# A change to a kernel

A Trainium2 kernel in raw Bass. Each change is traced through the code before it is run; then its result is given, and at the end why.

## The inputs

From the reference program:

~~~python
kernel_name = 'mk_gps_d1_gnn_r8_e12f5e'
~~~

The reference program's inputs, by name, type and shape:

~~~text
x: float32 [1250, 512]
src: int32 [41250]
dst: int32 [41250]
L0_gnn_W_self: float32 [512, 512]
L0_gnn_W_neigh: float32 [512, 512]
L0_gnn_b: float32 [512]
L0_mix_W_qkv: float32 [1536, 512]
L0_mix_b_qkv: float32 [1536]
L0_mix_W_out: float32 [512, 512]
L0_mix_b_out: float32 [512]
L0_ffn_router_w1: float32 [128, 512]
L0_ffn_router_b1: float32 [128]
L0_ffn_router_w2: float32 [8, 128]
L0_ffn_router_b2: float32 [8]
L0_ffn_norm_s_w: float32 [512]
L0_ffn_norm_s_b: float32 [512]
L0_ffn_norm_t_w: float32 [512]
L0_ffn_norm_t_b: float32 [512]
L0_ffn_sp_in_w: float32 [4, 1536, 512]
L0_ffn_sp_in_b: float32 [4, 1536]
L0_ffn_sp_out_w: float32 [4, 512, 512]
L0_ffn_sp_out_b: float32 [4, 512]
L0_ffn_tq_w: float32 [4, 512, 512]
L0_ffn_tq_b: float32 [4, 512]
L0_ffn_tk_w: float32 [4, 512, 512]
L0_ffn_tk_b: float32 [4, 512]
L0_ffn_tv_w: float32 [4, 512, 512]
L0_ffn_tv_b: float32 [4, 512]
L0_ffn_tp_w: float32 [4, 512, 512]
L0_ffn_tp_b: float32 [4, 512]
L0_ffn_cross_in_w: float32 [1536, 512]
L0_ffn_cross_in_b: float32 [1536]
L0_ffn_cross_out_w: float32 [512, 512]
L0_ffn_cross_out_b: float32 [512]
L0_ffn_norm_mlp_w: float32 [512]
L0_ffn_norm_mlp_b: float32 [512]
L0_ffn_mlp_w1: float32 [2048, 512]
L0_ffn_mlp_b1: float32 [2048]
L0_ffn_mlp_w2: float32 [512, 2048]
L0_ffn_mlp_b2: float32 [512]
~~~

## The kernel

This version passes the check below. Parts that the changes do not touch are left out, as marked.

~~~python
import numpy as np
from contextlib import ExitStack
import concourse.bass as bass
from concourse import mybir
F32 = mybir.dt.float32
F32R = mybir.dt.float32r
F16 = mybir.dt.float16
BF16 = mybir.dt.bfloat16
I32 = mybir.dt.int32
ACT = mybir.ActivationFunctionType
ALU = mybir.AluOpType
AX = mybir.AxisListType
NODES, D, HEADS, EXPERTS = 1250, 512, 8, 4
HD = D // HEADS
SCALE = HD ** -0.5
TOK = 125
NT = NODES // TOK
FB = D // 128
NP = 418
TP = 3 * NP
EDGES = 2 * 20000 + NODES
# ... lines 22 to 39 left out
W_GNN, W_MIX, W_MIXO, W_ATT = 0, 8, 20, 24
# ... lines 41 to 50 left out
NO = {name: k for k, name in enumerate(ORDER)}
W_MLP = len(ORDER)
MLP_ORDER = [("up", 0), ("up", 1), ("down", 0), ("up", 2), ("down", 1), ("up", 3), ("down", 2), ("down", 3)]
MLP_BLOCKS = [(kind, i, r) for kind, i in MLP_ORDER for r in range(4)]
def block_no(kind, i, r):
    return MLP_BLOCKS.index((kind, i, r))
PROBS, PT = 8, 4
ROUTE_STEPS = 10
EDGE_KEYS, EDGE_INSIDE, EDGE_BOUNDS, EDGE_DONE = 9, 21, 25, 28
AGG_OF, AGG_BANK = [0, 2, 3, 4], [0, 0, 3, 0]
OUT_BANK = 4
# ... lines 62 to 71 stand in the diff
        elif count == 2:
            sizes = [width // 2 // 2 * 2, width - width // 2 // 2 * 2]
        else:
            sizes = [width]
        pieces = [(2 * ((at + j) % 2), sum(sizes[:j]), sizes[j]) for j in range(count)]
        plan.append((width, pieces))
# ... lines 78 to 102 stand in the diff
        if n == 1:
            after += [("f", x) for x in range(FB + 1)]
        after += tile_pieces(n + 1, (0, 1))
    def turned(m):
# ... lines 107 to 117 stand in the diff
                if after and (after[0][0] != "s" or at >= last_batch(n, 7)):
# ... lines 119 to 133 stand in the diff
        if n == 8:
# ... lines 135 to 205 stand in the diff
        def sem(name):
            return ctx.enter_context(nc.semaphore(name))
        place = {"end": -(-nc.sbuf_base // 64) * 64}
        def sb(name, shape, dt, pos=None):
            pos = place["end"] if pos is None else pos
            size = 2 if dt in (F16, BF16) else 4
            for s in shape[1:]:
                size *= s
            place["end"] = pos + -(-size // 64) * 64
            assert place["end"] <= nc.sbuf_usable_end, name
            return nc.alloc_sbuf_tensor_at(name, shape, dt, offset=pos)
# ... lines 217 to 229 left out
        xa_at = place["end"]
        xa_hi = sb("xa_hi", [128, FB, TP], F32R)
        xa_lo = sb("xa_lo", [128, FB, TP], F32R)
        xb_at = place["end"]
        xb_hi = sb("xb_hi", [128, FB, TP], F32R)
        xb_lo = sb("xb_lo", [128, FB, TP], F32R)
        feat_at = place["end"]
        feat = sb("feat", [128, FB, TP], F32)
        work_at = place["end"]
        tok_a = sb("tok_a", [TOK, NT, D], F32, work_at)
        tok_b_at = place["end"]
# ... lines 241 to 263 left out
        assert place["end"] <= feat_at
# ... lines 265 to 268 left out
        assert place["end"] <= work_at
# ... lines 270 to 276 left out
        assert place["end"] <= xb_at
# ... lines 278 to 295 left out
        v_tok = sb("v_tok", [TOK, NT, 2, 128], F32R)
        probs_at = place["end"] + 64
        probs = sb("probs", [TOK, PROBS, NODES], F32, probs_at)
# ... lines 299 to 301 left out
        stats = sb("stats", [TOK, PROBS, 8], F32)
# ... lines 303 to 306 left out
        assert place["end"] <= probs_at + 4 * PROBS * NODES
# ... lines 308 to 312 left out
        assert place["end"] <= feat_at
# ... lines 314 to 319 left out
        assert place["end"] <= feat_at
        tok_x = sb("tok_x", [TOK, NT, D], F32, feat_at)
        post_at = place["end"]
# ... lines 323 to 335 left out
        assert place["end"] <= post_at + 4 * FB * TP
        hid_hi = [sb(f"hid_hi{x}", [128, FB, TP], F32R, at) for x, at in ((0, xa_at), (1, xb_at))]
        hid_lo = [sb(f"hid_lo{x}", [128, FB, TP], F32R, at + 4 * FB * TP) for x, at in ((0, xa_at), (1, xb_at))]
        down_w = lambda i: (down_hi, down_lo) if i < 3 else (last_hi, last_lo)
        ps = ctx.enter_context(nc.psum_tensor("ps", [128, 8, 512], F32))
# ... lines 341 to 410 left out
        s_score = sem("s_score")
        s_taken = sem("s_taken")
        s_rowmax = sem("s_rowmax")
        s_exp = sem("s_exp")
        s_recip = sem("s_recip")
        s_prob = sem("s_prob")
        s_pt = sem("s_pt")
        s_pt_hi = sem("s_pt_hi")
        s_pt_lo = sem("s_pt_lo")
        s_pv = sem("s_pv")
        s_o_half = sem("s_o_half")
        s_o = sem("s_o")
# ... lines 423 to 442 left out
        s_m_split = sem("s_m_split")
        s_up = sem("s_up")
        s_down = sem("s_down")
        s_gelu = sem("s_gelu")
        s_hid_hi = sem("s_hid_hi")
        s_hid = sem("s_hid")
        s_acc = sem("s_acc")
        s_out = sem("s_out")
        f32 = lambda ap: ap.bitcast(F32)
        TR1 = 12
        TR2 = TR1 + NT
# ... lines 454 to 460 stand in the diff
        def ring_of(n, m):
            return BASE_B[n] + 3 * n + 3 + m
        def plane_of(n):
            if n < 4:
                return xb_hi[:, n, :], xb_lo[:, n, :]
            if n < 8:
                return [(q_hi[:, :], q_lo[:, :]), (k_hi[:, :], k_lo[:, :]), (xc_rest[:, 0, :], xc_rest[:, 1, :]),
                        (xc_rest[:, 2, :], xc_rest[:, 3, :])][n - 4]
            return oc_hi[:, n - 8, :], oc_lo[:, n - 8, :]
        block = ctx.enter_context(nc.Block())
        @block.sync
        def _(sp):
# ... lines 473 to 477 left out
            def weights(k, source, slot=None):
                slot = k % 3 if slot is None else slot
                if not (isinstance(k, int) and k < 3):
                    sp.wait_ge(s_w_split, k - 2)
                sp.dma_start(w_raw[:, slot, :], source).then_inc(s_w_raw[slot], 16)
# ... lines 483 to 506 left out
            first = [e_sp * 16, e_tp * 16, 0]
            def attention_weights(n):
                for role, r in (("q", 1), ("k", 0), ("v", 2)):
# ... lines 510 to 517 left out
                    else:
                        weights(k, block_of(("w_sp", "w_tp", "w_cr")[n // 4], first[n // 4] + 4 * r + n % 4))
# ... lines 520 to 541 left out
            for j in range(FB):
                weights(NO["out_t", j], block_of("w_tp", first[1] + 12 + j))
# ... lines 544 to 579 left out
        def _(pool):
# ... lines 581 to 596 left out
            def split_to(k, slot, count, hi, lo):
                pool.wait_ge(s_w_raw[slot], 16 * count)
                if not isinstance(k, int):
                    carry_wait()
                pool.tensor_copy(hi, w_raw[:, slot, :]).then_inc(s_w_hi, 1)
                pool.wait_ge(s_w_hi, k + 1)
                pool.tensor_tensor(lo, w_raw[:, slot, :], f32(hi), ALU.subtract).then_inc(s_w_split, 1)
            def split(k):
                slot = k % 3
                split_to(k, slot, k // 3 + 1, w_hi[:, slot, :], w_lo[:, slot, :])
            def slot_left(k):
                role, n = next(ORDER[x] for x in range(k - 3, -1, -3) if ORDER[x][0] != "fold")
# ... lines 609 to 622 left out
            with pool.Fori(0, 4) as i:
                for r in range(3):
                    k, slot = W_MIX + 3 * i + r, (W_MIX + r) % 3
                    pool.wait_ge(s_w_used, k - 2)
                    split_to(k, slot, (W_MIX + r) // 3 + 1 + i, w_hi[:, slot, :], w_lo[:, slot, :])
# ... lines 628 to 631 left out
            pool.memset(mean_col[:, :], 1.0 / NODES).then_inc(s_const, 1)
# ... lines 633 to 647 left out
            def split_plane(n, p):
                pool.wait_ge(s_o, 10 * (n + 1))
                if n == 0:
                    pool.wait_ge(s_fold, FB + 1)
                    for x in range(2):
                        pool.wait_ge(s_fold_st[x], 32)
                if n == 4:
                    pool.wait_ge(s_score, BASE_P[8])
                if n == 6:
                    pool.wait_ge(s_pt, BASE_B[7] + last_batch(7, 7) + 1)
                if n == 8:
                    pool.wait_ge(s_v, 36)
                cols = slice(NP * p, NP * p + NP)
                hi, lo = plane_of(n)
                done = 6 * n + 2 * p
# ... lines 663 to 672 stand in the diff
                if n in CHAINED:
                    SIDE[n] += [(4, split_next, ("q", n + 1)), (6, split_next, ("k", n + 1)), (8, split_next, ("v", n + 1))]
            SIDE[1] += [(9 + j, split_fold, (j,)) for j in range(2 * FB)]
            SIDE[2] += [(9 + 3 * x + p, split_plane, (x, p)) for x in range(2) for p in range(3)]
            SIDE[3] += [(10 + p, split_plane, (2, p)) for p in range(3)]
            SIDE[4] += [(10 + p, split_plane, (3, p)) for p in range(3)]
            SIDE[7] += [(4 + 2 * j, split_next, ("out_t", j)) for j in range(3)]
            SIDE[7] += [(19, split_plane, (x, p)) for x in (4, 5, 6, 7) for p in range(3)]
            SIDE[7] += [(19, split_next, ("out_t", 3))] + [(19, split_next, (role, 8)) for role in "qkv"]
            SIDE[11] += [(4 + 2 * j, split_out, (j,)) for j in range(FB)]
            SIDE[11] += [(10 + 3 * x + p, split_plane, (8 + x, p)) for x in range(3) for p in range(3)]
            for role in "qkv":
# ... lines 685 to 691 stand in the diff
            pool.wait_ge(s_xn_back, 16)
            pool.wait_ge(s_ld_bias, 16)
            for t in range(NT):
                pool.tensor_tensor(tok_z[:, t, :], tok_z[:, t, :], bias_out[:, :], ALU.add).then_inc(s_resid, 1)
            def split_mlp(n):
                kind, i, r = MLP_BLOCKS[n]
                pool.wait_ge(s_m_raw[n % 3], 16 * (n // 3 + 1))
                if kind == "up":
                    q = 4 * i + r
                    hi, lo = w_hi[:, q % 3, :], w_lo[:, q % 3, :]
                    if q >= 3:
# ... lines 703 to 716 left out
            for m in range(12):
                t0, nt = TB[m // FB]
                span = slice(t0 * TOK, (t0 + nt) * TOK)
# ... lines 720 to 734 left out
        def _(act):
# ... lines 736 to 741 left out
            def banks_to_feature(base, targets):
                m = base
                for t0, nt in TB:
                    for f in range(FB):
                        act.wait_ge(s_tr, m + 1)
                        for x, (dst, sc, bi) in enumerate(targets):
                            o = dst[:, f, t0 * TOK:(t0 + nt) * TOK]
                            src = ps[:, 6 + m % 2, 0:nt * TOK]
                            if sc is None:
# ... lines 751 to 769 left out
            for j in range(FB):
# ... lines 771 to 773 left out
                act.activation(flat(feat[:, j, :]), wide(3 * (j % 2)), ACT.Relu, bias=vecs[:, V_GNN + j:V_GNN + j + 1])\
                    .then_inc(s_gnn, 1)
            with act.Fori(0, 4) as i:
                def mix_in(dst, bank, r, s):
                    act.wait_ge(s_w_used, W_MIX + 3 * i + (r + 1))
                    act.activation(flat(dst[:, :]), wide(bank), ACT.Identity,
# ... lines 780 to 783 left out
                act.activation(mix_k[:, 0:NODES], mix_k[:, 0:NODES], ACT.Exp, bias=small[:, 0:1],
                               accum_out=small[:, 1:2]).then_inc(s_mexp, 1)
                mix_in(mix_v, 0, 2, s_mv)
                for b, (t0, nt) in enumerate(TB):
                    act.wait_ge(s_mtr, 6 * i + (b + 1))
                    act.activation(mix_kt[:, t0:t0 + nt, :], ps[0:TOK, 6 + b % 2, 0:nt * 128]
# ... lines 790 to 803 left out
                bias, b0 = BIAS[n // 4]
                dst, p = (q_hi, k_hi)[x // 3], x % 3
                col = b0 + n % 4 + (4 if x < 3 else 0)
                if x < 3 and n >= 8:
                    act.wait_ge(s_fold_bias, 2)
                    bias, col = cq_bias, FB + n % 4
                act.activation(dst[:, NP * p:NP * p + NP], ps[:, x % 4, 0:NP], ACT.Identity, bias=bias[:, col:col + 1])\
                    .then_inc(s_unit_hi, 1)
            def fold_copy(x):
                act.wait_ge(s_fold, x + 1)
# ... lines 814 to 828 stand in the diff
                act.wait_ge(s_pv, BASE_B[n] + last_batch(n, g) + 1)
                if 10 * n + g:
                    act.wait_ge(s_o, 10 * n + g)
                act.activation(o_half[64 * h:64 * h + 64, :], ps[64 * (1 - h):64 * (1 - h) + 64, OUT_BANK, 0:2 * TOK],
                               ACT.Copy).then_inc(s_o_half, 1)
            def value_hi(n, b):
# ... lines 835 to 841 stand in the diff
                ins.then_inc(s_v_hi, 1)
            act.wait_ge(s_ld_ev, 32)
            for what, *at in SCALAR:
                if what == "u":
                    unit_hi(*at)
                if what == "f" and at[0] < FB:
                    fold_copy(*at)
                if what == "e":
                    exponent(*at)
                if what == "v":
                    value_hi(*at)
                if what == "t":
                    n, m, g, b = at
                    act.wait_ge(s_pt, BASE_B[n] + m + 1)
                    if BASE_B[n] + m >= PT:
                        act.wait_ge(s_pv, BASE_B[n] + m - PT + 1)
                    act.activation(pt_hi[:, (BASE_B[n] + m) % PT, :], ps[0:TOK, ring_bank(ring_of(n, m)), 0:4 * TOK], ACT.Copy)\
                        .then_inc(s_pt_hi, 1)
                if what == "o":
                    half_out(*at)
                if what == "j":
# ... lines 863 to 865 left out
            act.wait_ge(s_o, 10 * PASSES)
            act.wait_ge(s_v, 36)
            for p in range(3):
                act.activation(oc_hi[:, 3, NP * p:NP * p + NP], feat[:, 3, NP * p:NP * p + NP], ACT.Copy).then_inc(s_oc_hi, 1)
            def root(b):
                t0, nt = TB[b]
                act.wait_ge(s_end, 8 * b + 3)
                act.activation(end_r[:, 1, t0:t0 + nt], end_r[:, 0, t0:t0 + nt], ACT.Sqrt).then_inc(s_end_sqrt, 1)
            def bends(b):
                nt = TB[b][1]
# ... lines 876 to 896 left out
        def _(dve):
            wide = lambda b: ps[:, b:b + 3, 0:NP]
            flat = lambda ap: ap.rearrange("p (a n) -> p a n", a=3)
            dve.memset(f32(xa_hi[:, :, NODES:TP]), 0.0)
            dve.memset(f32(xa_lo[:, :, NODES:TP]), 0.0)
# ... lines 902 to 905 left out
            for half in range(2):
                s, o = slice(ROW * half, ROW * half + ROW), slice(ROW * (1 - half), ROW * (1 - half) + ROW)
                dve.tensor_copy(identb_half[s, :], ident[o, :]).then_inc(s_constv, 1)
                dve.tensor_copy(mask_half[s, :], causal_mask[o, :]).then_inc(s_constv, 1)
            def norm(n, src, dst):
# ... lines 911 to 921 left out
                dve.reciprocal(q, r).then_inc(s_ln, 1)
# ... lines 923 to 934 left out
            def banks_to_feature(base, targets):
                m = base
                for t0, nt in TB:
                    for f in range(FB):
                        dve.wait_ge(s_tr_act, m - GAP[base] + 1)
                        span = slice(t0 * TOK, (t0 + nt) * TOK)
                        src = ps[:, 6 + m % 2, 0:nt * TOK]
                        if targets[0][2] is None:
                            hi, lo = targets[0][:2]
                            dve.tensor_tensor(lo[:, f, span], src, f32(hi[:, f, span]), ALU.subtract).then_inc(s_tr_dve, 1)
                        else:
# ... lines 946 to 948 left out
                            for x, (hi, lo, sc, bi) in enumerate(targets):
# ... lines 950 to 953 left out
                            for x, (hi, lo, sc, bi) in enumerate(targets):
# ... lines 955 to 978 left out
            assert done[0] == EDGE_KEYS
# ... lines 980 to 991 left out
            assert done[0] == EDGE_INSIDE
# ... lines 993 to 998 left out
            assert done[0] == EDGE_BOUNDS
# ... lines 1000 to 1006 left out
            assert done[0] == EDGE_DONE
            dve.tensor_copy(small[:, 7:8], small[:, 5:6]).then_inc(s_hot_free, 2)
            count = dve.alloc_register("hot_count")
            dve.reg_mov(count, 0)
            def chunk_rows(w, p):
                n = dve.snap(count, min_val=0, max_val=NCH * NW)
                dve.wait_ge(s_hot_free, n + 1)
                for c in range(CH):
                    row = onehot[:, bass.ds((n % 2) * CH + c, 1), :].rearrange("p o n -> p (o n)")
                    low = low_t[:, bass.ds(p, 1), c:c + 1].rearrange("p o c -> p (o c)")
                    key = key_t[:, bass.ds(p, 1), c:c + 1].rearrange("p o c -> p (o c)")
                    dve.tensor_scalar(row[:, 0:ET], iota_h[0:ET, 0:ET], low, None, ALU.is_equal)
                    ins = dve.tensor_scalar(row[:, ET:ET + DH], iota_h[0:ET, :], win_key[0:ET, bass.ds(w, 1)], key,
                                            ALU.add, ALU.is_equal)
                ins.then_inc(s_hot, 1)
                dve.reg_add(count, count, 1)
# ... lines 1023 to 1033 left out
            dve.reciprocal(inv_deg[:, :], agg_tmp[:, :]).then_inc(s_agg_dve, 1)
# ... lines 1035 to 1044 left out
            with dve.Fori(0, 4) as i:
                dve.wait_ge(s_mk, i + 1)
                dve.tensor_reduce(small[:, 0:1], mix_k[:, 0:NODES], AX.X, ALU.max, negate=True).then_inc(s_mmax, 1)
                dve.wait_ge(s_mexp, i + 1)
                dve.reciprocal(small[:, 2:3], small[:, 1:2]).then_inc(s_mrecip, 1)
                for b, (t0, nt) in enumerate(TB):
                    dve.wait_ge(s_mtr, 6 * i + (3 + b + 1))
                    dve.tensor_copy(mix_vt[:, t0:t0 + nt, :], ps[0:TOK, 6 + (b + 1) % 2, 0:nt * 128]
# ... lines 1053 to 1055 left out
                for h in range(2):
                    s = slice(64 * h, 64 * h + 64)
# ... lines 1058 to 1062 left out
            for j in range(FB):
                dve.wait_ge(s_w_used, W_MIXO + j + 1)
                dve.scalar_tensor_tensor(flat(feat[:, j, :]), wide(3 * (j % 2)), vecs[:, V_MIXO + j:V_MIXO + j + 1],
                                         flat(feat[:, j, :]), ALU.add, ALU.add).then_inc(s_mixout, 1)
# ... lines 1067 to 1071 left out
            dve.memset(f32(xa_hi[:, :, NODES:TP]), 0.0)
            dve.memset(f32(xa_lo[:, :, NODES:TP]), 0.0)
# ... lines 1074 to 1085 left out
            dve.reciprocal(route[:, 10:11], route[:, 9:10]).then_inc(s_route, 1)
# ... lines 1087 to 1109 left out
            def unit_lo(n, x):
                dve.wait_ge(s_unit_hi, 6 * n + x + 1)
                bias, b0 = BIAS[n // 4]
                (hi, lo), p = ((q_hi, q_lo), (k_hi, k_lo))[x // 3], x % 3
                col = b0 + n % 4 + (4 if x < 3 else 0)
                if x < 3 and n >= 8:
                    bias, col = cq_bias, FB + n % 4
                cols = slice(NP * p, NP * p + NP)
                dve.scalar_tensor_tensor(lo[:, cols], ps[:, x % 4, 0:NP], bias[:, col:col + 1], f32(hi[:, cols]),
                                         ALU.add, ALU.subtract).then_inc(s_unit_lo, 1)
            def fold_bias():
                dve.wait_ge(s_fold, FB + 1)
                dve.tensor_reduce(cq_bias[:, 0:FB], ps[:, (6 + FB) % 4, 0:2 * FB].rearrange("p (j x) -> p j x", x=2),
                                  AX.X, ALU.add).then_inc(s_fold_bias, 1)
# ... lines 1124 to 1156 stand in the diff
                dve.wait_ge(s_v_hi, 3 * n + b + 1)
                src = ps[0:TOK, ring_bank(ring_of(n, b - 3)), 0:nt * 128].rearrange("p (t d) -> p t d", d=128)
                for h in range(2):
                    s, o = slice(64 * h, 64 * h + 64), slice(64 * (1 - h), 64 * (1 - h) + 64)
                    ins = dve.tensor_tensor(v_tok[:, t0:t0 + nt, h, o], src[:, :, s], f32(v_tok[:, t0:t0 + nt, h, s]), ALU.subtract)
                ins.then_inc(s_v_lo, 1)
            def project(j):
                dve.wait_ge(s_pj, j + 1)
                if j:
                    dve.wait_ge(s_pj_d, 3 * j)
                dve.scalar_tensor_tensor(flat(proj_tmp[:, :]), wide(3 * (j % 2)), tp_vecs[:, 12 + j:13 + j],
# ... lines 1168 to 1172 left out
            for what, *at in VECTOR:
                if what == "u":
                    unit_lo(*at)
                if what == "f" and at[0] == FB:
                    fold_bias()
                if what == "s":
                    shift(*at)
                if what == "r":
                    recip(*at)
                if what == "v":
                    value_lo(*at)
                if what == "t":
                    n, m, g, b = at
                    slot = (BASE_B[n] + m) % PT
                    dve.wait_ge(s_pt_hi, BASE_B[n] + m + 1)
                    if BASE_B[n] + m >= PT:
                        dve.wait_ge(s_pv, BASE_B[n] + m - PT + 1)
                    dve.tensor_tensor(pt_lo[:, slot, :], ps[0:TOK, ring_bank(ring_of(n, m)), 0:4 * TOK], f32(pt_hi[:, slot, :]),
                                      ALU.subtract).then_inc(s_pt_lo, 1)
                if what == "o":
                    out_tiles(*at)
                if what == "j":
                    for j in range(FB):
                        project(j)
            for p in range(3):
                dve.wait_ge(s_oc_hi, p + 1)
                cols = slice(NP * p, NP * p + NP)
                dve.tensor_tensor(oc_lo[:, 3, cols], feat[:, 3, cols], f32(oc_hi[:, 3, cols]), ALU.subtract).then_inc(s_oc_lo, 1)
            dve.memset(f32(h2_hi[:, :, NODES:TP]), 0.0)
            dve.memset(f32(h2_lo[:, :, NODES:TP]), 0.0)
            def summed(t):
# ... lines 1204 to 1208 left out
                if t + 1 in [t0 + nt for t0, nt in TB]:
                    ins.then_inc(s_end, 1)
            def spread(b):
                t0, nt = TB[b]
                dve.wait_ge(s_end, 8 * b + 1)
                for t in range(t0, t0 + nt):
# ... lines 1215 to 1217 left out
                dve.tensor_scalar(end_r[:, 0, t0:t0 + nt], end_mv[:, t0:t0 + nt, 1], EPS, None, ALU.add).then_inc(s_end, 1)
            def scaled(b):
                t0, nt = TB[b]
                v, r, q, h = (end_r[:, x, t0:t0 + nt] for x in range(4))
                dve.wait_ge(s_end_sqrt, b + 1)
                dve.reciprocal(q, r).then_inc(s_end, 1)
# ... lines 1224 to 1232 left out
                for t in range(t0, t0 + nt):
                    dve.tensor_scalar(tok_z[:, t, :], tok_x[:, t, :], end_mv[:, t, 0:1], end_r[:, 1, t:t + 1],
                                      ALU.subtract, ALU.mult).then_inc(s_z, 1)
            def rest(b):
                t0, nt = TB[b]
                span = slice(t0 * TOK, (t0 + nt) * TOK)
# ... lines 1239 to 1279 left out
        def _(pe):
            def linear(k, slot, x_hi, x_lo, bank, first=True, last=True):
                pe.wait_ge(s_w_split, k + 1)
                parts = ((w_hi, x_hi), (w_hi, x_lo), (w_lo, x_hi))
                for c in range(FB):
                    for n, (w, x) in enumerate(parts):
                        for p in range(3):
                            ins = pe.matmul(ps[:, (bank + p) % 8, 0:NP], w[:, slot, 128 * c:128 * c + 128],
                                            x[:, c, NP * p:NP * p + NP], start=(first and c == 0 and n == 0),
                                            stop=(last and c == FB - 1 and n == 2))
                ins.then_inc(s_w_used, 1)
            def to_feature(base, norm_no, src):
                m = base
                for t0, nt in TB:
                    pe.wait_ge(s_ln_done, NT * norm_no + t0 + nt)
                    for f in range(FB):
                        if m - base >= 2:
                            pe.wait_ge(s_tr_dve, TRD[base] + (m - base) - 1)
                        for t in range(nt):
                            ins = pe.transpose(ps[:, 6 + m % 2, t * TOK:(t + 1) * TOK],
                                               src[:, t0 + t, 128 * f:128 * f + 128], ident[0:TOK, 0:TOK])
                        ins.then_inc(s_tr, 1)
                        m += 1
            def to_nodes(base, readers, read_base):
                for t in range(NT):
                    if t >= 2:
                        pe.wait_ge(readers, read_base + t - 1)
                    for f in range(FB):
                        ins = pe.transpose(ps[0:TOK, 6 + t % 2, 128 * f:128 * f + 128],
                                           feat[:, f, t * TOK:(t + 1) * TOK], ident[:, :])
# ... lines 1310 to 1313 left out
            for x, src in enumerate((src_low, edge_key)):
# ... lines 1315 to 1326 left out
            count = pe.alloc_register("hot_used")
            pe.reg_mov(count, 0)
            def chunk_counts(bank, first, last):
                n = pe.snap(count, min_val=0, max_val=NCH * NW)
                pe.wait_ge(s_hot, n + 1)
                for c in range(CH):
                    row = onehot[:, bass.ds((n % 2) * CH + c, 1), :].rearrange("p o n -> p (o n)")
                    ins = pe.matmul(ps[0:ET, bank, 0:DH], row[:, 0:ET], row[:, ET:ET + DH],
                                    start=(first and c == 0), stop=(last and c == CH - 1), skip_group_check=True)
                ins.then_inc(s_hot_free, 1)
                if last:
                    pe.matmul(ps[0:1, 4, 0:1], identb[:, 0:1], identb[:, 0:1], start=True, stop=True).then_inc(s_win, 1)
                pe.reg_add(count, count, 1)
# ... lines 1340 to 1350 left out
            def aggregate(f, bank):
                for t in range(NT):
                    for p in range(3):
                        ins = pe.matmul(ps[:, bank + p, 0:NP], tok_a[:, t, 128 * f:128 * f + 128],
# ... lines 1355 to 1366 left out
            for j in range(FB):
# ... lines 1368 to 1372 left out
                linear(W_GNN + 2 * j, 2 * j % 3, xa_hi, xa_lo, 3 * (j % 2), last=False)
                linear(W_GNN + 2 * j + 1, (2 * j + 1) % 3, xb_hi, xb_lo, 3 * (j % 2), first=False)
            pe.wait_ge(s_gnn, 4)
            with pe.Fori(0, 4) as i:
# ... lines 1377 to 1380 left out
                for m in range(6):
                    src, (t0, nt) = (mix_k if m < 3 else mix_v), TB[m % 3]
# ... lines 1383 to 1390 left out
                    for t in range(nt):
                        ins = pe.transpose(ps[0:TOK, 6 + m % 2, 128 * t:128 * t + 128],
                                           src[:, (t0 + t) * TOK:(t0 + t + 1) * TOK], ident[:, :])
# ... lines 1394 to 1425 left out
            def unit(n, x):
# ... lines 1427 to 1437 left out
                if n not in (0, 8) and x < 4:
                    pe.wait_ge(s_taken, 2 * (BASE_P[n] - (x < 2)))
# ... lines 1440 to 1444 left out
                for c in range(FB):
                    for y, (w, src) in enumerate(((w_hi, x_hi), (w_hi, x_lo), (w_lo, x_hi))):
# ... lines 1447 to 1449 left out
            def fold(x):
                bank = (6 + x) % 4
# ... lines 1452 to 1458 left out
                if x < FB:
                    for m in range(FB):
                        for y, (o, w) in enumerate(((wo_hi, wq_hi), (wo_hi, wq_lo), (wo_lo, wq_hi))):
                            ins = pe.matmul(ps[:, bank, :], o[:, m, 128 * x:128 * x + 128], w[:, m, :],
                                            start=(m == 0 and y == 0), stop=(m == FB - 1 and y == 2))
                else:
                    for j in range(FB):
                        for m in range(FB):
                            for y, w in enumerate((wq_hi, wq_lo)):
                                ins = pe.matmul(ps[:, bank, 2 * j:2 * j + 2], w[:, m, 128 * j:128 * j + 128], bo_parts[:, m, :],
                                                start=(m == 0 and y == 0), stop=(m == FB - 1 and y == 1))
                ins.then_inc(s_fold, 1)
            def values(n, b):
                k = NO["v", n]
                t0, nt = TB[b]
                r = ring_of(n, b - 3)
                pe.wait_ge(s_w_split, k + 1)
                if n:
                    pe.wait_ge(s_pt_lo, BASE_B[n] - 2 + b)
                for t in range(nt):
                    for c in range(FB):
                        for y, (x, w) in enumerate(((xa_hi, w_hi), (xa_hi, w_lo), (xa_lo, w_hi))):
                            ins = pe.matmul(ps[0:TOK, ring_bank(r), 128 * t:128 * t + 128],
# ... lines 1482 to 1490 stand in the diff
                    pe.wait_ge(s_unit_lo, 6 * n + 6)
# ... lines 1492 to 1498 stand in the diff
                    pe.matmul(ps[0:TOK, bank + h, 0:w], q_hi[r, tile], k_hi[r, first:first + w], start=True, stop=False)
                if masked:
                    off = TOK * (1 - t % 2)
                    for one, mask in ((identb, causal_mask), (identb_half, mask_half)):
                        for h, r in enumerate(rows):
                            pe.matmul(ps[0:TOK, bank + h, w - 2 * TOK:w], one[r, 0:TOK], mask[r, off:off + 2 * TOK],
                                      start=False, stop=False, skip_group_check=True)
                for h, r in enumerate(rows):
                    pe.matmul(ps[0:TOK, bank + h, 0:w], q_lo[r, tile], k_hi[r, first:first + w], start=False, stop=False)
# ... lines 1508 to 1539 stand in the diff
            def project(j, cs):
                k = NO["out_t", j]
                for c in cs:
                    hi, lo = plane_of(4 + c)
                    pe.wait_ge(s_plane, 6 * (5 + c))
                    for y, (w, x) in enumerate(((w_hi, hi), (w_hi, lo), (w_lo, hi))):
                        for p in range(3):
                            ins = pe.matmul(ps[:, 3 * (j % 2) + p, 0:NP], w[:, k % 3, 128 * c:128 * c + 128], x[:, NP * p:NP * p + NP],
# ... lines 1548 to 1554 stand in the diff
                    fold(*at)
                if what == "v":
                    values(*at)
                if what == "s":
                    score(*at)
                if what == "t":
                    turned(*at)
                if what == "p":
                    product(*at)
                if what == "j":
                    pe.wait_ge(s_taken, 2 * BASE_P[8])
                    pe.wait_ge(s_w_split, NO["out_t", 1] + 1)
                    project(0, (0, 1, 2))
                    pe.wait_ge(s_o, 80)
                    pe.wait_ge(s_pt_lo, BASE_B[8])
# ... lines 1570 to 1576 left out
            def rows_by(bank, x_hi, x_lo, t, hi, lo):
                for c in range(FB):
                    for n, (x, w) in enumerate(((x_hi, hi), (x_hi, lo), (x_lo, hi))):
                        ins = pe.matmul(ps[0:TOK, bank, :], x[:, c, t * TOK:(t + 1) * TOK], w[:, c, :],
# ... lines 1581 to 1588 left out
            def turn(b):
                t0, nt = TB[b]
                pe.wait_ge(s_z, t0 + nt)
                for f in range(FB):
# ... lines 1593 to 1595 left out
                    for t in range(nt):
                        ins = pe.transpose(ps[:, 4 + m % 2, t * TOK:(t + 1) * TOK], tok_z[:, t0 + t, 128 * f:128 * f + 128],
                                           ident[0:TOK, 0:TOK])
                    ins.then_inc(s_z_tr, 1)
            def up(q, p):
                for c in range(FB):
                    for n, (w, x) in enumerate(((w_hi, h2_hi), (w_hi, h2_lo), (w_lo, h2_hi))):
# ... lines 1603 to 1647 left out
def kernel(**inputs):
# ... lines 1649 to 1700 left out
    out = nc.dram_tensor("out", [NODES, D], F32, kind="ExternalOutput").ap()
# ... lines 1702 to 1704 left out
~~~

## The check

Each version is built for the chip and then run in the instruction-level simulator with its race detector on. The run must end, and the outputs must be finite and agree with the reference within bounds. A version can fail by a data race, a semaphore race, a deadlock, NaN or inf, wrong values, a read of memory that it has not written, or a refusal by the build. The simulator fills memory that was never written with NaN and refuses most reads of bytes that still belong to an earlier tile. The race detector takes semaphore waits and drains, with what follows from them, as order. Queue order serves between TensorE's matmuls and transposes, except in the row-tile case below; on another engine it does not order a compute instruction's write after an earlier compute instruction's read, whatever the distance. It also counts as data races, when nothing orders them, two engines on one PSUM bank and 32-partition quadrant, reads included; two matmuls from different row tiles of one tiling mode into one bank and quadrant; and two Pool instructions in which different Q7 cores both read or both write the same 16 partitions, the cores being counted from each operand's start partition. A wait on an engine's compute instruction covers its earlier compute instructions. Most reads of SBUF or PSUM bytes last written under another tensor's name are refused, padding included.

## Change 1, to the kernel above

~~~diff
--- before.py
+++ after.py
@@ -62,10 +62,15 @@
 T_BANK, T_BANKS = 5, 3
 AHEAD = 3
 ROW = 64
-def score_plan(causal):
+TB = [(0, 4), (4, 4), (8, 2)]
+PAIRS = [(0, 1, 2, 3, 4), (4, 3, 2, 1, 0), (0, 1, 2, 3, 4)]
+CAUSAL = [False, True, False]
+def tile_of(n, u):
+    return 2 * PAIRS[n // 4][u // 2] + u % 2
+def score_plan(pairs, causal):
     plan, at = [], 0
-    for t in range(NT):
-        width = 2 * TOK * (t // 2 + 1) if causal else NODES
+    for u in range(NT):
+        width = 2 * TOK * (pairs[u // 2] + 1) if causal else NODES
         count = -(-width // 512)
         if count == 3:
             sizes = [416, 418, 416]
@@ -78,25 +83,29 @@
         at += count
     assert at % 2 == 0
     return plan
-PLAN = [score_plan(causal) for causal in (False, True, False)]
-BATCHES = [[(g, b) for g in range(NT) for b in range(g // 2 + 1 if causal else 5)] for causal in (False, True, False)]
+PLAN = [score_plan(*x) for x in zip(PAIRS, CAUSAL)]
+BATCHES = [[(y, b) for y in range(NT) for b in range(pairs[y // 2] + 1 if causal else 5)] for pairs, causal in zip(PAIRS, CAUSAL)]
 BASE_B = [sum(len(BATCHES[x // 4]) for x in range(n)) for n in range(PASSES + 1)]
 BASE_P = [sum(len(pieces) for x in range(n) for _, pieces in PLAN[x // 4]) for n in range(PASSES + 1)]
 BASE_C = [sum(len(pieces) > 1 for x in range(n) for _, pieces in PLAN[x // 4]) for n in range(PASSES + 1)]
 CHAINED = [n for n in range(PASSES - 1) if n != 7]
-def last_batch(n, g):
-    return max(m for m, (x, _) in enumerate(BATCHES[n // 4]) if x == g)
-def pieces_to(n, t):
-    return BASE_P[n] + sum(len(PLAN[n // 4][x][1]) for x in range(t))
-def combined_to(n, t):
-    return BASE_C[n] + sum(len(PLAN[n // 4][x][1]) > 1 for x in range(t))
+def batches_of(n, y):
+    return [m for m, (x, _) in enumerate(BATCHES[n // 4]) if x == y]
+def last_batch(n, y):
+    return batches_of(n, y)[-1]
+def last_reader(n, tiles):
+    return max(m for m, (_, b) in enumerate(BATCHES[n // 4]) if 2 * b in tiles or 2 * b + 1 in tiles)
+def pieces_to(n, u):
+    return BASE_P[n] + sum(len(PLAN[n // 4][x][1]) for x in range(u))
+def combined_to(n, u):
+    return BASE_C[n] + sum(len(PLAN[n // 4][x][1]) > 1 for x in range(u))
 def tile_pieces(n, tiles):
-    return [("s", n, t, j) for t in tiles for j in range(len(PLAN[n // 4][t][1]))]
+    return [("s", n, u, j) for u in tiles for j in range(len(PLAN[n // 4][u][1]))]
 def opening(n):
-    return [("u", n, x) for x in range(6)] + tile_pieces(n, (0, 1)) + [("v", n, b) for b in range(3)] + tile_pieces(n, (2, 3))
+    return [("u", n, x) for x in range(6)] + tile_pieces(n, (0, 1)) + [("v", n, b) for b in range(3)]
 def steps_of(n):
     seq, steps = BATCHES[n // 4], []
-    own, after = tile_pieces(n, range(4, NT)), []
+    own, after = tile_pieces(n, range(2, NT)), []
     chained = n in CHAINED
     if chained:
         after = [("u", n + 1, x) for x in range(6)]
@@ -107,11 +116,15 @@
         if m < len(seq):
             steps.append(("t", n, m, *seq[m]))
     for m in range(AHEAD):
+        if m < 2:
+            steps.append(own.pop(0))
         turned(m)
-    for m, (g, b) in enumerate(seq):
+    for m, (y, b) in enumerate(seq):
         at = min(m + AHEAD, len(seq)) - 1
+        ends = m == last_batch(n, y)
         if own:
-            if at >= last_batch(n, own[0][2] // 2 * 2 - 3):
+            free = own[0][2] < 4 or at >= last_batch(n, own[0][2] // 2 * 2 - 3)
+            if free and (b == 0 or not ends):
                 steps.append(own.pop(0))
         else:
             for _ in range(2 if len(after) > len(seq) - m else 1):
@@ -119,15 +132,12 @@
                     steps.append(after.pop(0))
         if chained and m >= len(seq) - 3:
             steps.append(("v", n + 1, m - len(seq) + 3))
-        steps.append(("p", n, m, g, b))
-        if m == last_batch(n, g):
-            steps.append(("o", n, g))
+        steps.append(("p", n, m, y, b))
+        if ends:
+            steps.append(("o", n, y))
         turned(m + AHEAD)
-    assert not own
-    steps += after
-    if chained:
-        steps += tile_pieces(n + 1, (2, 3))
-    return steps
+    assert not own, (n, own)
+    return steps + after
 def all_steps():
     steps = opening(0)
     for n in range(PASSES):
@@ -135,71 +145,81 @@
             steps += [("j",)] + opening(8)
         steps += steps_of(n)
     return steps
-def needs(n, g):
-    return [(n, t, g % 2) for t in (g // 2 * 2, g // 2 * 2 + 1)]
-def scalar_steps():
-    steps, ready, held, turns = [], [], [], 0
-    for step in all_steps():
+STEPS = all_steps()
+def values_behind():
+    steps, held = [], []
+    for step in STEPS:
         if step[0] == "v" and step[1] in (0, 8):
             steps.append(step)
         elif step[0] == "v":
+            _, n, b = step
+            left = len(BATCHES[(n - 1) // 4]) - 3 + b
+            while held and last_reader(n - 1, range(TB[held[0][2]][0], sum(TB[held[0][2]]))) < left:
+                steps.append(held.pop(0))
+            steps.append(("tick",))
             held.append(step)
-        elif step[0] == "t":
-            _, n, m, g, b = step
-            if b == 0:
-                for e in needs(n, g):
-                    for r in [r for r in ready if r[1] == e]:
-                        ready.remove(r)
-                        steps.append(("e", *e))
-            steps.append(step)
-            for r in sorted(ready, key=lambda r: (r[1][0], r[1][1] // 2, r[1][2], r[1][1])):
-                if r[0] < turns:
-                    ready.remove(r)
-                    steps.append(("e", *r[1]))
-                    break
-            turns += 1
-        elif step[0] == "s":
-            _, n, t, j = step
-            if j == len(PLAN[n // 4][t][1]) - 1:
-                ready += [(turns, (n, t, h)) for h in range(2)]
-        elif step[0] != "p":
+        else:
             steps.append(step)
             if step[0] == "o" and step[2] == NT - 1:
                 steps += held
                 held = []
     return steps
+def scalar_steps():
+    steps, ready, ticks = [], [], 0
+    behind = values_behind()
+    def release(count):
+        for _ in range(count):
+            if ready and ready[0][0] < ticks:
+                steps.append(("e", *ready.pop(0)[1]))
+    for x, step in enumerate(behind):
+        if step[0] == "t":
+            _, n, m, y, b = step
+            if b == 0:
+                while ready and ready[0][1] <= (n, y // 2 * 2 + 1, y % 2):
+                    steps.append(("e", *ready.pop(0)[1]))
+            steps.append(step)
+            after = next((z for z in behind[x + 1:] if z[0] == "p"), None)
+            if after is None or after[2] != last_batch(after[1], after[3]):
+                release(1)
+            ticks += 1
+        elif step[0] == "tick":
+            ticks += 1
+            release(2)
+        elif step[0] == "s":
+            _, n, u, j = step
+            if j == len(PLAN[n // 4][u][1]) - 1:
+                ready += [(ticks, (n, u, h)) for h in range(2)]
+        elif step[0] != "p":
+            steps.append(step)
+            if step[0] == "v":
+                ticks += 1
+                release(1)
+    assert not ready
+    return steps
 SCALAR = scalar_steps()
 EXP_NO = {e[1:]: x + 1 for x, e in enumerate(e for e in SCALAR if e[0] == "e")}
 def vector_steps():
-    turn_of, turns = {}, 0
-    for step in SCALAR:
-        turns += step[0] == "t"
+    follows = {}
+    for x, step in enumerate(SCALAR):
         if step[0] == "e":
-            n, t, h = step[1:]
-            turn_of[n, t // 2, h] = turns
-    steps, waiting, held, turns = [], sorted(turn_of, key=lambda r: turn_of[r]), [], 0
-    for step in all_steps():
-        if step[0] == "v" and step[1] in (0, 8):
+            after = next((z for z in SCALAR[x + 1:] if z[0] in "tv"), None)
+            follows.setdefault(after, []).append(step[1:])
+    steps = []
+    for step in values_behind():
+        if step[0] in "tv":
+            for n, u, h in follows.get(step, []):
+                if u % 2:
+                    steps.append(("r", n, u, (h,)))
+                elif h:
+                    steps.append(("r", n, u, (0, 1)))
+        if step[0] not in ("p", "tick"):
             steps.append(step)
-        elif step[0] == "v":
-            held.append(step)
-        elif step[0] == "t":
-            _, n, m, g, b = step
-            for r in list(waiting):
-                if turn_of[r] + 1 <= turns or b == 0 and r == (n, g // 2, g % 2):
-                    waiting.remove(r)
-                    steps.append(("r", *r))
-            steps.append(step)
-            turns += 1
-        elif step[0] != "p":
-            steps.append(step)
-            if step[0] == "o" and step[2] == NT - 1:
-                steps += held
-                held = []
-    assert not waiting
     return steps
 VECTOR = vector_steps()
-RECIP_NO = {r[1:]: x + 1 for x, r in enumerate(r for r in VECTOR if r[0] == "r")}
+RECIP_NO = {}
+for x, r in enumerate(r for r in VECTOR if r[0] == "r"):
+    for h in r[3]:
+        RECIP_NO[r[1], r[2], h] = x + 1
 def build(nc, A, out):
     ctx = ExitStack()
     with ctx:
@@ -454,7 +474,6 @@
         TR3 = TR2 + 12
         GAP = {0: 0, TR2: NT}
         TRD = {0: 0, TR2: 12}
-        TB = [(0, 4), (4, 4), (8, 2)]
         BIAS = [(sp_vecs, 0), (tp_vecs, 0), (vecs, V_CIN)]
         def ring_bank(r):
             return T_BANK + r % T_BANKS
@@ -663,10 +682,10 @@
                 pool.tensor_copy(hi[:, cols], feat[:, n % 4, cols]).then_inc(s_plane, 1)
                 pool.wait_ge(s_plane, done + 1)
                 pool.tensor_tensor(lo[:, cols], feat[:, n % 4, cols], f32(hi[:, cols]), ALU.subtract).then_inc(s_plane, 1)
-            def prob(n, t, h):
-                slot = (20 * n + 2 * t + h) % PROBS
-                pool.wait_ge(s_recip, RECIP_NO[n, t // 2, h])
-                p = probs[:, slot, 0:PLAN[n // 4][t][0]]
+            def prob(n, u, h):
+                slot = (20 * n + 2 * u + h) % PROBS
+                pool.wait_ge(s_recip, RECIP_NO[n, u, h])
+                p = probs[:, slot, 0:PLAN[n // 4][u][0]]
                 pool.tensor_scalar(p, p, stats[:, slot, 7:8], 1.0, ALU.mult, ALU.mult).then_inc(s_prob, 1)
             SIDE = {n: [] for n in range(PASSES)}
             for n in range(PASSES):
@@ -685,7 +704,7 @@
                 split_next(role, 0)
             for n in range(PASSES):
                 for x in range(20):
-                    prob(n, x // 4 * 2 + x % 2, x // 2 % 2)
+                    prob(n, x // 2, x % 2)
                     for at, task, args in SIDE[n]:
                         if at == x or at > 19 and x == 19:
                             task(*args)
@@ -814,15 +833,15 @@
                 if x >= 2:
                     act.wait_ge(s_fold_st[x % 2], 16)
                 act.activation(fold_out[:, x % 2, :], ps[:, (6 + x) % 4, :], ACT.Copy).then_inc(s_fold_act, 1)
-            def exponent(n, t, h):
-                many = len(PLAN[n // 4][t][1]) > 1
-                if many:
-                    act.wait_ge(s_rowmax, combined_to(n, t + 1))
+            def exponent(n, u, h):
+                width, pieces = PLAN[n // 4][u]
+                if len(pieces) > 1:
+                    act.wait_ge(s_rowmax, combined_to(n, u + 1))
                 else:
-                    act.wait_ge(s_taken, 2 * pieces_to(n, t + 1))
-                slot = (20 * n + 2 * t + h) % PROBS
-                p, st = probs[:, slot, 0:PLAN[n // 4][t][0]], stats[:, slot, :]
-                least = 3 if many else 0
+                    act.wait_ge(s_taken, 2 * pieces_to(n, u + 1))
+                slot = (20 * n + 2 * u + h) % PROBS
+                p, st = probs[:, slot, 0:width], stats[:, slot, :]
+                least = 3 if len(pieces) > 1 else 0
                 act.activation(p, p, ACT.Exp, scale=-1.0, bias=st[:, least:least + 1], accum_out=st[:, 4:5]).then_inc(s_exp, 1)
             def half_out(n, g):
                 h = g % 2
@@ -835,7 +854,7 @@
                 t0, nt = TB[b]
                 act.wait_ge(s_v, 3 * n + b + 1)
                 if n:
-                    act.wait_ge(s_pv, BASE_B[n])
+                    act.wait_ge(s_pv, BASE_B[n - 1] + last_reader(n - 1, range(t0, t0 + nt)) + 1)
                 src = ps[0:TOK, ring_bank(ring_of(n, b - 3)), 0:nt * 128].rearrange("p (t d) -> p t d", d=128)
                 for h in range(2):
                     ins = act.activation(v_tok[:, t0:t0 + nt, h, 64 * h:64 * h + 64], src[:, :, 64 * h:64 * h + 64], ACT.Copy)
@@ -1124,33 +1143,36 @@
                 dve.wait_ge(s_fold_bias, 1)
                 dve.tensor_tensor(cq_bias[:, FB:2 * FB], cq_bias[:, 0:FB], vecs[:, V_CIN + 4:V_CIN + 8], ALU.add)\
                     .then_inc(s_fold_bias, 1)
-            def shift(n, t, j):
-                if j == 0 and t >= 4:
-                    dve.wait_ge(s_pt, BASE_B[n] + last_batch(n, t // 2 * 2 - 3) + 1)
-                if j == 0 and t < 4 and n:
-                    dve.wait_ge(s_pt, BASE_B[n - 1] + last_batch(n - 1, t // 2 * 2 + 7) + 1)
-                bank, first, w = PLAN[n // 4][t][1][j]
-                dve.wait_ge(s_score, pieces_to(n, t) + j + 1)
-                slot = (20 * n + 2 * t) % PROBS
+            def shift(n, u, j):
+                width, pieces = PLAN[n // 4][u]
+                if j == 0 and u >= 4:
+                    dve.wait_ge(s_pt, BASE_B[n] + last_batch(n, u // 2 * 2 - 3) + 1)
+                if j == 0 and u < 4 and n:
+                    dve.wait_ge(s_pt, BASE_B[n - 1] + last_batch(n - 1, u // 2 * 2 + 7) + 1)
+                bank, first, w = pieces[j]
+                dve.wait_ge(s_score, pieces_to(n, u) + j + 1)
+                slot = (20 * n + 2 * u) % PROBS
                 for h in range(2):
                     dve.tensor_scalar(probs[:, slot + h, first:first + w], ps[0:TOK, bank + h, 0:w], -SCALE, None, ALU.mult,
                                       ALU.min, accum_out=stats[:, slot + h, j:j + 1]).then_inc(s_taken, 1)
-                count = len(PLAN[n // 4][t][1])
+                count = len(pieces)
                 if count > 1 and j == count - 1:
-                    dve.wait_ge(s_taken, 2 * pieces_to(n, t + 1))
+                    dve.wait_ge(s_taken, 2 * pieces_to(n, u + 1))
                     dve.tensor_reduce(stats[:, slot:slot + 2, 3:4], stats[:, slot:slot + 2, 0:count], AX.X, ALU.min)\
                         .then_inc(s_rowmax, 1)
-            def recip(n, pair, h):
-                slot = (20 * n + 4 * pair) % PROBS + h
-                dve.wait_ge(s_exp, max(EXP_NO[n, t, h] for t in (2 * pair, 2 * pair + 1)))
-                dve.reciprocal(stats[:, slot:slot + 3:2, 7:8], stats[:, slot:slot + 3:2, 4:5]).then_inc(s_recip, 1)
-            def out_tiles(n, g):
-                s = slice(64 * (g % 2), 64 * (g % 2) + 64)
+            def recip(n, u, heads):
+                slot = (20 * n + 2 * u) % PROBS
+                first, end = slot + heads[0], slot + heads[-1] + 1
+                dve.wait_ge(s_exp, max(EXP_NO[n, u, h] for h in heads))
+                dve.reciprocal(stats[:, first:end, 7:8], stats[:, first:end, 4:5]).then_inc(s_recip, 1)
+            def out_tiles(n, y):
+                s = slice(64 * (y % 2), 64 * (y % 2) + 64)
                 bias, b0 = BIAS[n // 4]
-                dve.wait_ge(s_o_half, 10 * n + g + 1)
-                if n >= 4 and g == 0:
+                pair = PAIRS[n // 4][y // 2]
+                dve.wait_ge(s_o_half, 10 * n + y + 1)
+                if n >= 4 and y == 0:
                     dve.wait_ge(s_plane, 6 * (n - 3))
-                dve.scalar_tensor_tensor(feat[s, n % 4, 2 * TOK * (g // 2):2 * TOK * (g // 2 + 1)], ps[s, OUT_BANK, 0:2 * TOK],
+                dve.scalar_tensor_tensor(feat[s, n % 4, 2 * TOK * pair:2 * TOK * (pair + 1)], ps[s, OUT_BANK, 0:2 * TOK],
                                          bias[s, b0 + 8 + n % 4:b0 + 9 + n % 4], o_half[s, :], ALU.add, ALU.add).then_inc(s_o, 1)
             def value_lo(n, b):
                 t0, nt = TB[b]
@@ -1482,9 +1504,10 @@
                                             x[:, c, (t0 + t) * TOK:(t0 + t + 1) * TOK], w[:, k % 3, 128 * c:128 * c + 128],
                                             start=(c == 0 and y == 0), stop=(c == FB - 1 and y == 2))
                 ins.then_inc(s_v, 1)
-            def score(n, t, j):
-                bank, first, w = PLAN[n // 4][t][1][j]
-                c = pieces_to(n, t) + j
+            def score(n, u, j):
+                bank, first, w = PLAN[n // 4][u][1][j]
+                t = tile_of(n, u)
+                c = pieces_to(n, u) + j
                 if c - BASE_P[n] >= 2:
                     pe.wait_ge(s_taken, 2 * c - 2)
                 else:
@@ -1492,7 +1515,7 @@
                     if n == 2:
                         pe.wait_ge(s_fold_act, FB)
                         pe.wait_ge(s_fold_bias, 1)
-                masked = n // 4 == 1 and j == len(PLAN[1][t][1]) - 1
+                masked = n // 4 == 1 and j == len(PLAN[1][u][1]) - 1
                 rows = [slice(ROW * h, ROW * h + ROW) for h in range(2)]
                 tile = slice(t * TOK, (t + 1) * TOK)
                 for h, r in enumerate(rows):
@@ -1508,32 +1531,32 @@
                 for h, r in enumerate(rows):
                     ins = pe.matmul(ps[0:TOK, bank + h, 0:w], q_hi[r, tile], k_lo[r, first:first + w], start=False, stop=True)
                 ins.then_inc(s_score, 1)
-            def turned(n, m, g, b):
+            def turned(n, m, y, b):
                 r = ring_of(n, m)
                 if b == 0:
-                    pe.wait_ge(s_prob, 20 * n + 2 * g + 2)
+                    pe.wait_ge(s_prob, 20 * n + 4 * (y // 2) + y % 2 + 3)
                 if m < 3:
                     pe.wait_ge(s_v_lo, 3 * n + m + 1)
                 else:
                     pe.wait_ge(s_pt_lo, BASE_B[n] + m - 2)
                 for x in range(4):
-                    kt, t = 2 * b + x // 2, g // 2 * 2 + x % 2
-                    slot = (20 * n + 2 * t + g % 2) % PROBS
+                    kt, u = 2 * b + x // 2, y // 2 * 2 + x % 2
+                    slot = (20 * n + 2 * u + y % 2) % PROBS
                     ins = pe.transpose(ps[0:TOK, ring_bank(r), x * TOK:(x + 1) * TOK], probs[:, slot, kt * TOK:(kt + 1) * TOK],
                                        ident[0:TOK, 0:TOK])
                 ins.then_inc(s_pt, 1)
-            def product(n, m, g, b):
+            def product(n, m, y, b):
                 slot = (BASE_B[n] + m) % PT
                 pe.wait_ge(s_pt_lo, BASE_B[n] + m + 1)
-                if b == 0 and 10 * n + g:
-                    pe.wait_ge(s_o, 10 * n + g)
+                if b == 0 and 10 * n + y:
+                    pe.wait_ge(s_o, 10 * n + y)
                 if m == 0:
                     pe.wait_ge(s_v_lo, 3 * n + 3)
-                last = 2 * (max(y for x, y in BATCHES[n // 4] if x == g) + 1) - 1
+                last = 2 * len(batches_of(n, y)) - 1
                 for x in range(2):
                     kt = 2 * b + x
                     for part in (pt_hi, pt_lo):
-                        ins = pe.matmul(ps[:, OUT_BANK, 0:2 * TOK], v_tok[:, kt, g % 2, :],
+                        ins = pe.matmul(ps[:, OUT_BANK, 0:2 * TOK], v_tok[:, kt, y % 2, :],
                                         part[:, slot, 2 * TOK * x:2 * TOK * (x + 1)],
                                         start=(kt == 0 and part is pt_hi), stop=(kt == last and part is pt_lo))
                 ins.then_inc(s_pv, 1)
@@ -1548,7 +1571,7 @@
                                             start=(c == 0 and y == 0), stop=(c == 3 and y == 2))
                 return ins
             pe.wait_ge(s_constv, 6)
-            for what, *at in all_steps():
+            for what, *at in STEPS:
                 if what == "u":
                     unit(*at)
                 if what == "f":
~~~

### Trace

1. The diff, hunk by hunk.
 - Plan: `TB` moves to module level. `PAIRS`/`CAUSAL` reverse the pair order in passes 4 to 7, and `tile_of` maps a position u to a tile.
 - `BATCHES` and `last_batch` are re-indexed by y; `batches_of` and `last_reader` are new. `opening` and `steps_of` move the score pieces of positions 2, 3 to the start of a pass.
 - `values_behind`, `scalar_steps`, `vector_steps` and `RECIP_NO` are rewritten: ACT and DVE order, `s_exp`, `s_recip`.
 - Pool: `prob` order becomes u, then h.
 - ACT: `exponent` indexing, and the `s_pv` wait of `value_hi` on `v_tok`.
 - DVE: `shift`, `recip`, `out_tiles`.
 - PE: `score`, `turned`, `product`, and the loop over `STEPS`.

2. Shapes. Causal widths are 1250, 1250, 1000, 1000, 750, 750, 500, 500, 250, 250. Pieces are 3+3+2+2+2+2+1+1+1+1 = 18, which is even, so the assertion holds. The other plans have 30. The 750 splits into 374+376, and every last piece is at least 250 wide, so `w - 2 * TOK` is never negative. `tile_of(4, 0)` is 8 and `tile_of(4, 9)` is 1. u and t share parity, so `off` picks the right mask half. Keys 0 to 250*(pair+1) match the batches b = 0..pair, and `last = 2 * len(batches_of(n, y)) - 1` gives 9 for y=0 and 1 for y=9. `out_tiles` writes columns by `PAIRS`, so the results land under the right tiles.

3. Does `assert not own` hold for 30 batches? Causal own has 12 pieces. Two pop before `turned(0)` and `turned(1)`, then u3 at m=0, 1. u4 needs at >= 9, so it goes at m=7, 8; m=9 ends a y and is skipped; u5 goes at 10, 11. u6 and u7 go at 15, 16, u8 and u9 at 21, 22. Own is empty. `after` has 12 entries from m=23: two per step reach the s pieces at m=26, where at=28 >= last_batch(7)=27. For 50 batches own ends at m=33. Both close.

4. Are exponentials always ready before their transposes? `turned` for y=2 is issued at step m=7 in both plans, with u3 scored by m=3 (m=1 causal). Causal: y=4 at step 15, u5 done at 11; y=6 at 21, u7 done at 16; y=8 at 25, u9 done at 22. Non-causal: y=4, 6, 8 at 17, 27, 37 with u5, u7, u9 done at 13, 23, 33. The forced loop `ready[0][1] <= (n, y // 2 * 2 + 1, y % 2)` therefore emits the needed e before that t, and `assert not ready` holds after (11, 9, 1).

5. Recips. `follows` places each before the first t or v that follows its e in SCALAR. The t/v order in `values_behind` is the same, and no e lacks a follower, since the last one precedes t of y=9. Even u gives one recip for both heads, odd u one each. ready is popped in (n, u, h) order, so `RECIP_NO` rises in the order of Pool's `prob(n, x // 2, x % 2)`. The largest `EXP_NO` is waited. Slices `first:end` are one or two slots.

6. `s_prob` threshold: y=0 needs u0h0 and u1h0, the third prob, and `0 + 0 + 3` is 3. y=1 gives 4. y=2 gives 7 (u3h0), y=9 gives 20. Correct.

7. Probs slots. u and u-4 share slots, and `shift` at u=4 waits for `s_pt` past y=1. Across passes, u=0 (slot 20n) follows the previous u=6, 7 and waits for y=7; u=2 follows u=8, 9 and waits for y=9. Those transposes waited on Pool's probs, which waited on recips, so the statistics columns are ordered as well. ACT's new accumulator write comes after a shift that stands behind the old recip on DVE.

8. Does the earlier `value_hi` overwrite live `v_tok`? Non-causal: b=0 covers tiles 0-3, last reader m=46. It is emitted at the v1 place and waits `BASE_B[n-1] + 47`. Products 47 to 49 read tiles 4 to 9. b=1 covers tiles 4-7, last reader m=48, emitted at the v2 place and waiting for 49. b=2 waits for 50. Causal: b=0 has last reader m=29, so `29 < 28` and `29 < 29` fail and all are held to the end; their waits are 30, 24 and 10, which cover y=9 b=0, y=5 b=2 and y=1 b=4. `value_lo` on DVE waits on `s_v_hi`, so it inherits the order.

9. Could that early placement deadlock? ACT's v0 needs PE's v0 and product 46, both ahead of v1 on PE. ACT's v1 needs product 48, ahead of v2. PE's v1 needs `s_pt_lo` of batch 48, whose t step was placed at m=45. In general an ACT or DVE step depends on PE steps at or before its place, and PE on their earlier places, plus recips put before t. No cycle shows.

10. PSUM. Score pieces alternate banks 0-1 and 2-3, and `s_taken >= 2 * c - 2` frees the pair two pieces back. Pieces of u=2 start at c-base = 6 (non-causal), waiting 10 relative to the pass: pieces 0 to 4 taken. Value tiles keep ring positions between the passes; the `s_pt_lo` wait covers the old reader, `s_v_lo` the next transpose. Bank 4 is guarded by `s_o` at 10n+y. Units start only after own is empty, so no later score of the pass reads overwritten q or k.

11. Pool side tasks. `split_next` at x=4, 6, 8 asks for weights used by earlier units and values. Planes 4 to 7 stand after prob 19, and plane 6 waits on pass 7's y=7, whose u=6, 7 use slots 0-3, unchanged by the reordering. `out_tiles` at n=7 needs `s_plane` 24, met in pass 4. Bodies of `slot_left` and `split_fold` are partly left out.

12. Forecast. The riskiest new access is ACT overwriting `v_tok` tiles 0-3 while products 47 to 49 are pending; `act.wait_ge(s_pv, BASE_B[n - 1] + last_reader(...) + 1)` closes it. The schedule counts, thresholds and tile mapping agree, so a pass is expected, with residual risk in the left-out lines.

Verdict before the run: it passes the check (chance of passing: 85 in 100).

### Result

The version passed the check. It also gave the right result on a Trainium2 chip.

## Why change 1 passed

A near version deadlocked:

~~~text
DeadlockException: Deadlock detected!
simulate(): machine quiescent with 42 timeline(s) still parked — deadlock:
  core 0 I-1182: parked on SemWait { wait: SyncWait { sync_type: semaphore, id: 173, ant_name: Some("s_recip"), wait_mode: sem_ge_imm, wait_value: Some(77), wait_reg: None }, receive_overhead_ns: 35 }
  core 0 I-15675: parked on SemWait { wait: SyncWait { sync_type: semaphore, id: 180, ant_name: Some("s_o"), wait_mode: sem_ge_imm, wait_value: Some(49), wait_reg: None }, receive_overhead_ns: 29 }
[cut]
~~~

From that version to this one:

~~~diff
--- before.py
+++ after.py
@@ -63,4 +63,5 @@
 AHEAD = 3
 ROW = 64
+TB = [(0, 4), (4, 4), (8, 2)]
 PAIRS = [(0, 1, 2, 3, 4), (4, 3, 2, 1, 0), (0, 1, 2, 3, 4)]
 CAUSAL = [False, True, False]
@@ -149,11 +150,16 @@
     steps, held = [], []
     for step in STEPS:
-        if step[0] == "v":
-            steps += held
+        if step[0] == "v" and step[1] in (0, 8):
+            steps.append(step)
+        elif step[0] == "v":
+            _, n, b = step
+            left = len(BATCHES[(n - 1) // 4]) - 3 + b
+            while held and last_reader(n - 1, range(TB[held[0][2]][0], sum(TB[held[0][2]]))) < left:
+                steps.append(held.pop(0))
             steps.append(("tick",))
-            held = [step]
+            held.append(step)
         else:
             steps.append(step)
-            if held and (step[0] == "o" or held[0][1] in (0, 8)):
+            if step[0] == "o" and step[2] == NT - 1:
                 steps += held
                 held = []
@@ -469,5 +475,4 @@
         GAP = {0: 0, TR2: NT}
         TRD = {0: 0, TR2: 12}
-        TB = [(0, 4), (4, 4), (8, 2)]
         BIAS = [(sp_vecs, 0), (tp_vecs, 0), (vecs, V_CIN)]
         def ring_bank(r):
~~~

The easiest place to break is where ACT's copy of the next pass's values into `v_tok` sits among its `half_out` steps. In causal pass 4, `last_reader` for tiles 0-3 is batch 29, the only product of y=9. So `value_hi(5, 0)` waits for `s_pv` to reach `BASE_B[4]` + 30.

The near version released a held value at the next "o". That put it right after `("o", 4, 7)`, ahead of `("o", 4, 8)` on ACT. Product 29 waits for `s_o` 49, which needs `out_tiles` for y=8, which needs the `half_out` queued behind the blocked copy: a cycle. The message shows this `s_o` wait of 49. The `s_recip` wait of 77 is likely Pool's `prob(5, 1, 0)` (15 reciprocals a pass, 75 + 2), starved behind it.

Here the `while held and last_reader(...) < left` test gives `29 < 28` and `29 < 29`, both false, so all three values wait for `step[2] == NT - 1`, after `("o", 4, 9)`. In a non-causal pass 46 < 48 and 48 < 49 allow early release, since those products lie ahead on PE and need no later ACT step.

The rule comes from the code: an in-order queue must not wait for a product that needs a later step of the same queue. The near version's message confirms it.

The trace in hindsight. The forecast was right. Steps 8 and 9 decided it. Step 8 found that `29 < 28` and `29 < 29` fail, holding the causal values, with waits 30, 24 and 10; these recount correctly. Step 9 gave the general order argument but spelled out only the non-causal case. It did not follow the `s_o` link from y=8 to the product of y=9, the cycle that the hold prevents. Step 11 rested partly on left-out bodies of `slot_left` and `split_fold`; the pass settles that doubt for the simulator, and the correct chip result is reported separately.

To carry over. When copies that wait for the last reader of a buffer are moved earlier in an in-order queue, check for each pass shape, the reversed causal order included, that this last product needs no step placed behind the copy on the same queue.
